# A change to a kernel

A Trainium2 kernel in raw Bass. Each change is traced through the code before it is run; then its result is given, and at the end why.

## The inputs

From the reference program:

~~~python
kernel_name = 'mk_lm_tower_d2_tok_ids256_r4_262116'
~~~

The reference program's inputs, by name, type and shape:

~~~text
x: int32 [16, 128]
L0_tok_emb: float32 [64, 128]
L0_tok_W_upd: float32 [128, 128]
L0_tok_b_upd: float32 [128]
L0_tok_W_f: float32 [128, 128]
L0_tok_b_f: float32 [128]
L0_tok_decay_param: float32 [1]
L0_tok_norm_g: float32 [128]
L0_tok_norm_b: float32 [128]
L0_tok_cms_ln_g: float32 [4, 128]
L0_tok_cms_ln_b: float32 [4, 128]
L0_tok_cms_W1: float32 [4, 128, 512]
L0_tok_cms_b1: float32 [4, 512]
L0_tok_cms_W2: float32 [4, 512, 128]
L0_tok_cms_b2: float32 [4, 128]
L0_tok_head_W: float32 [128, 64]
L0_tok_head_b: float32 [64]
L0_ffn_gate_w: float32 [64, 8]
L0_ffn_gate_b: float32 [8]
L0_ffn_w1: float32 [8, 64, 256]
L0_ffn_b1: float32 [8, 256]
L0_ffn_w2: float32 [8, 256, 64]
L0_ffn_b2: float32 [8, 64]
L1_attn_w_qkv: float32 [192, 64]
L1_attn_w_proj: float32 [64, 64]
L1_attn_b_proj: float32 [64]
L1_attn_rel_bias: float32 [127]
L1_ffn_router_w1: float32 [64, 32]
L1_ffn_router_b1: float32 [32]
L1_ffn_router_w2: float32 [32, 6]
L1_ffn_router_b2: float32 [6]
L1_ffn_expert_w1: float32 [6, 64, 64]
L1_ffn_expert_b1: float32 [6, 64]
L1_ffn_expert_w2: float32 [6, 64, 64]
L1_ffn_expert_b2: float32 [6, 64]
L1_ffn_expert_w3: float32 [6, 64, 64]
L1_ffn_expert_b3: float32 [6, 64]
~~~

## The kernel

This version passes the check below. Parts that the changes do not touch are left out, as marked.

~~~python
from contextlib import ExitStack
import numpy as np
import concourse.bass as bass
from concourse import mybir
F32 = mybir.dt.float32
F16 = mybir.dt.float16
I32 = mybir.dt.int32
U32 = mybir.dt.uint32
ALU = mybir.AluOpType
ACT = mybir.ActivationFunctionType
AX = mybir.AxisListType.X
P = 128
# ... lines 13 to 16 left out
class Ring:
    def __init__(self, banks, filled, freed):
        self.banks, self.filled, self.freed = banks, filled, freed
        self.at, self.readers = {}, []
    def add(self, key, reader):
        self.at[key] = len(self.readers)
        self.readers.append(reader)
    def bank(self, key):
        return self.banks[self.at[key] % len(self.banks)]
    def number(self, key):
        return self.at[key] + 1
    def wait_free(self, pe, key):
        before = self.at[key] - len(self.banks)
        if before >= 0:
            reader = self.readers[before]
            pe.wait_ge(self.freed[reader], self.readers[:before + 1].count(reader))
    def wait_read(self, eng, key):
        reader = self.readers[self.at[key]]
        eng.wait_ge(self.freed[reader], self.readers[:self.at[key] + 1].count(reader))
def build(nc, a, out):
    NB, S = a["x"].shape
    V, D = a["L0_tok_emb"].shape
    L, _, FF = a["L0_tok_cms_W1"].shape
    FC = FF // P
    _, E, W = None, *a["L0_ffn_gate_w"].shape[::-1]
    EF = a["L0_ffn_w1"].shape[2]
    EC = EF // P
    T = NB * S
    NT = T // P
    GT = 4
    NG = NT // GT
    GN = GT * P
# ... lines 49 to 55 left out
    X, RH = a["L1_ffn_router_w1"].shape[0] and a["L1_ffn_expert_w1"].shape[0], a["L1_ffn_router_w1"].shape[1]
    XP = X // 2
    assert S == P and D == P and W == 64 and SLOTS % P == 0 and V == 64 and P == 2 * WS
    assert L == 4 and NG == 4
    STEP = [(0, 0), (0, 1), (0, 2), (0, 3), (1, 0), (1, 1), (1, 2), (2, 0), (2, 1), (1, 3), (3, 0), (3, 1),
            (2, 2), (2, 3), (3, 2), (3, 3)]
    NSTEP = len(STEP)
    AT = {lg: n for n, lg in enumerate(STEP)}
# ... lines 64 to 73 stand in the diff
        if n + 2 < NSTEP:
            i, g = STEP[n + 2]
            ahead = i == 0 or AT[i - 1, g] < n
            PLAN += [("turn", n + 2), ("down", n)] if ahead else [("down", n), ("turn", n + 2)]
        else:
            PLAN.append(("down", n))
# ... lines 80 to 83 left out
    for s in range(NT + LAG_A + LAG_P + 1):
        if s < NT:
            PLAN2.append(("scores", s))
        if s % GT == 1 and s // GT + 2 < NG:
            PLAN2.append(("returned", s // GT + 2))
        if 0 <= s - 1 < NT:
            PLAN2.append(("weights", s - 1))
# ... lines 91 to 111 left out
    with ExitStack() as ctx:
        def sb(name, shape, dt=F32):
            return ctx.enter_context(nc.sbuf_tensor(name, shape, dt))
        def sem(name):
# ... lines 116 to 124 left out
        rank6 = sb("rank6", [P, X])
# ... lines 126 to 146 left out
        decay = sb("decay", [P, 4])
# ... lines 148 to 189 left out
        keep_mem = scan_io[:, 0, :]
# ... lines 191 to 195 left out
        hn = sb("hn", [P, NG, GN])
        hT = sb("hT", [P, 2, GN])
        hp = sb("hp", [P, 2, 2, GN], F16)
        gT = sb("gT", [P, 2, FC, GN])
        assert T <= FC * GN
        tokens = gT[0:1, 0, :, :].rearrange("p c n -> p (c n)")[:, 0:T].bitcast(I32)
        tokens16 = gT[0:1, 1, :, :].rearrange("p c n -> p (c n)")[:, 0:T // 2].bitcast(F16)
        st = sb("st", [P, 2, GT, 6])
# ... lines 204 to 209 stand in the diff
        z0 = sb("z0", [P, NT, W + 1])
        z0T = sb("z0T", [W, 2, GN])
        zf = sb("zf", [P, 2, GT, W])
        zs = sb("zs", [P, NT, RW], F16)
        zT = sb("zT", [P, ZB, GN], F16)
        ex = sb("ex", [P, 2, GN])
# ... lines 216 to 246 left out
        yp = sb("yp", [P, GT, W])
        ya = sb("ya", [P, GT, W])
        yc = sb("yc", [P, GT, W])
        yn = sb("yn", [P, GT, W])
# ... lines 251 to 264 left out
        rhf = w2_flat[0:RH, NT * W:NT * W + 2 * GN].rearrange("p (b n) -> p b n", b=2)
        rhp = stream_flat[0:2 * RH, 2 * XP * GN:2 * XP * GN + GN].bitcast(F16).rearrange("p (b n) -> p b n", b=2)
        tl = sb("tl", [P, GT, X])
        tm = sb("tm", [P, GT])
        td = sb("td", [P, GT, X])
        te = sb("te", [P, GT, X])
# ... lines 271 to 277 stand in the diff
        tb = sb("tb", [P, GT])
        o1 = sb("o1", [P, GT, X])
        o2 = sb("o2", [P, GT, X])
        tdl = sb("tdl", [P, GT])
# ... lines 282 to 285 left out
        route = sb("route", [P, NT, X])
        h1T = scan_io[:, :, :].rearrange("p a n -> p (a n)")[:, 0:2 * XP * GN].rearrange("p (b q n) -> p b q n", b=2, q=XP)
        h2T = stream_flat[:, 0:2 * XP * GN].rearrange("p (b q n) -> p b q n", b=2, q=XP)
        res = w2_flat[:, 0:NT * W].rearrange("p (t w) -> p t w", t=NT)
        banks = [ctx.enter_context(nc.psum_tensor(f"bank{i}", [P, 512], F32)) for i in range(8)]
        wide = Ring(banks[0:4], sem("wide_filled"), {"act": sem("wide_freed_act"), "dve": sem("wide_freed_dve")})
        turn = Ring(banks[4:6], sem("turn_filled"), {"act": sem("turn_freed_act")})
        outp = Ring(banks[6:8], sem("outp_filled"), {"act": sem("outp_freed_act"), "dve": sem("outp_freed_dve")})
        turn.add("emb", "act")
        turn.add("rows", "act")
        outp.add("table", "dve")
# ... lines 297 to 303 stand in the diff
                    outp.add(("y", n - 2), "dve")
            if what == "turn":
# ... lines 306 to 310 left out
                outp.add(("o", n), "dve")
            if what == "prep" and n == 4:
# ... lines 313 to 328 stand in the diff
        XG = ST // 4
        for k in range(XG):
# ... lines 331 to 337 left out
        for what, n in PLAN2:
# ... lines 339 to 363 left out
            if what == "third":
                wide.add(("eo", *n), "dve")
        LNS, NEXT, HT, ZT = [], [], [], []
        for what, n in PLAN:
            if what == "front" and n >= 2:
                LNS += [("y", n - 2), ("c", AT[0, n - 2])]
                NEXT.append(AT[0, n - 2])
            if what == "turn":
                HT.append(("hT", n))
# ... lines 373 to 384 stand in the diff
                LNS.append(("a1", n))
            if what == "turn_a1":
                ZT.append(("a1", n))
            if what == "project":
                ZT.append(("oT", n))
                LNS.append(("f1", n))
            if what == "rows":
                ZT.append(("f1", n))
        ZT_LAST = {"f0": (outp, lambda g: ("gate", g)), "a1": (outp, lambda g: ("v", g)),
                   "oT": (outp, lambda g: ("proj", g)), "f1": (wide, lambda g: ("h1", g, XP - 1))}
        ZS = [k for k in LNS if k[0] == "f0"]
        for k in LNS:
            if k[0] == "a1":
                ZS.append(k)
            if k[0] == "f1":
                ZS += [("oT", k[1]), k]
        in_emb, in_tok, in_rows, in_wf, in_norm = map(sem, ["in_emb", "in_tok", "in_rows", "in_wf", "in_norm"])
        in_w1 = [sem(f"in_w1_{i}") for i in range(L)]
        in_w2 = [sem(f"in_w2_{i}") for i in range(L)]
        in_b2, in_head, in_gate, in_exp, in_att, in_x1, in_xbd = map(
            sem, ["in_b2", "in_head", "in_gate", "in_exp", "in_att", "in_x1", "in_xbd"])
        zero_rows, scattered, ye_out, stored = map(sem, ["zero_rows", "scattered", "ye_out", "stored"])
        rows_back = [sem(f"rows_back_{k}") for k in range(XG)]
        gathered = [sem(f"gathered_{g}") for g in range(NG)]
# ... lines 409 to 424 stand in the diff
        def bm(ap, n):
            return ap.unsqueeze(1).broadcast_to([ap.shape[0], n, ap.shape[1]])
# ... lines 427 to 430 left out
        def group(g):
            return slice(g * GT, (g + 1) * GT)
        block = ctx.enter_context(nc.Block())
        @block.sync
        def _(sp):
# ... lines 436 to 456 left out
            for i in range(2):
# ... lines 458 to 461 left out
                sp.dma_start(wst[half, C_X:C_N].rearrange("d (e f) -> d e f", e=X), a["L1_ffn_expert_w1"].rearrange("e d f -> d e f")).then_inc(in_x1, 16)
# ... lines 463 to 478 left out
            for g in range(NG):
                sp.dma_start(yg[:, group(g), :], ybuf[g * GN:(g + 1) * GN, :].rearrange("(t p) w -> p t w", p=P)).then_inc(gathered[g], 16)
            for g in range(NG):
                sp.wait_ge(res_ready, g + 1)
                sp.dma_start(out.rearrange("b s w -> s b w")[:, group(g), :], res[:, group(g), :]).then_inc(stored, 16)
            sp.wait_ge(stored, 16 * NG)
        @block.gpsimd
        def _(pool):
            steps = [0]
            def link(ins):
                steps[0] += 1
                ins.then_inc(pool_step, 1)
                pool.wait_ge(pool_step, steps[0])
            def signal(ins, s, value):
                ins.then_inc(s, 1)
                pool.wait_ge(s, value)
            link(nc.gpsimd.memset(ident[:, :], 0.0))
            signal(nc.gpsimd.affine_select(out=ident[:, :], in_=ident[:, :], compare_op=ALU.not_equal, fill=1.0, base=0,
                                           pattern=[[-1, P]], channel_multiplier=1), ident_ready, 1)
            for i in range(2):
# ... lines 499 to 504 stand in the diff
            signal(nc.gpsimd.memset(zeros, 0.0), zeros_ready, 1)
            nc.gpsimd.dma_start(xbuf[0:SLOTS, :].rearrange("(p k) w -> p (k w)", p=P), empty.bitcast(F16)).then_inc(zero_rows, 16)
# ... lines 507 to 534 left out
            def ln_root(key):
                k = LNS.index(key)
                pool.wait_ge(stats_ready, k + 1)
# ... lines 538 to 540 left out
            def add_b2(n):
                i, g = STEP[n]
                k = NEXT.index(n)
                pool.wait_ge(x_ready, k + 1)
                signal(nc.gpsimd.tensor_tensor(xb[:, group(g), :], x[:, group(g), :], bm(b2[:, i, :], GT), ALU.add), xb_ready, k + 1)
# ... lines 546 to 548 left out
            for what, n in PLAN:
                if what == "front" and n >= 2:
                    ln_root(("y", n - 2))
                    ln_root(("c", AT[0, n - 2]))
                    add_b2(AT[0, n - 2])
                if what == "down" and STEP[n][0] + 1 < L:
                    m = AT[STEP[n][0] + 1, STEP[n][1]]
                    ln_root(("c", m))
                    add_b2(m)
                if what == "head":
# ... lines 559 to 565 stand in the diff
                                                     in_=zs[:, t, :], in_offset=None).then_inc(scattered, 16)
            for e in range(E):
                pool.wait_ge(ye_ready, e + 1)
# ... lines 569 to 573 left out
            def low_values(g):
                pool.wait_ge(vf_ready, g + 1)
                v5 = vf[:, g % 2, :].rearrange("p (t h i d) -> p t h i d", t=2 * GT, h=HP, i=2)
                for i in range(2):
                    part = slice(i * WS, (i + 1) * WS)
                    at = slice(i * (HD + 1), i * (HD + 1) + HD)
                    signal(nc.gpsimd.tensor_tensor(vz[part, g % 2, 1, :, :, at], v5[part, :, :, i, :], vz[part, g % 2, 0, :, :, at], ALU.subtract),
                           vlo_ready, 2 * g + i + 1)
            def sub_max(t):
                pool.wait_ge(smx_ready, t + 1)
                if t >= 2:
                    pool.wait_ge(pexp_ready, t - 1)
                signal(nc.gpsimd.tensor_tensor(sd[:, t % 2, :, :], sm[:, t % 2, :, :], bc(smx[:, t % 2, :], WS), ALU.subtract), sd_ready, t + 1)
            def low_weights(t):
                pool.wait_ge(pexp_ready, t + 1)
# ... lines 589 to 603 left out
        def _(act):
            steps = [0]
            def link(ins):
                steps[0] += 1
                ins.then_inc(act_step, 1)
                act.wait_ge(act_step, steps[0])
# ... lines 610 to 614 left out
            load(rows[0:L, :], a["L0_tok_cms_ln_g"], in_rows)
            load(rows[L:2 * L, :], a["L0_tok_cms_ln_b"], in_rows)
# ... lines 617 to 624 left out
            for g in range(NG):
                c = slice(g * GN, (g + 1) * GN)
                copy(tokens16[:, c], tokens[:, c]).then_inc(tok16_ready, 1)
                if g == 0:
                    act.wait_ge(turn.filled, turn.number("emb"))
# ... lines 630 to 635 stand in the diff
            def wait_hT(k):
                if k >= 2:
                    kind, n = HT[k - 2]
                    if kind == "hT":
                        act.wait_ge(hp_ready, n + 1)
                    else:
                        act.wait_ge(outp.filled, outp.number(("head", n)))
            def zT_copy(key):
                i = ZT.index(key)
                act.wait_ge(turn.filled, turn.number(key))
                if i >= ZB:
                    kind, g = ZT[i - ZB]
# ... lines 648 to 655 stand in the diff
                    wait_hT(k)
                    if n >= 2:
                        act.wait_ge(wide.filled, wide.number(("h", n - 2, FC - 1)))
                    b, gain, shift = turn.bank(("hT", n))[:, :], cols[:, i:i + 1], cols[:, L + i:L + i + 1]
                    nc.scalar.activation(hp[:, n % 2, 0, :], b, ACT.Identity, bias=shift, scale=gain).then_inc(hi_ready, 1)
                    nc.scalar.activation(hT[:, k % 2, :], b, ACT.Identity, bias=shift, scale=gain).then_inc(turn.freed["act"], 1)
                if what == "up":
                    i = STEP[n][0]
                    for c in range(FC):
# ... lines 665 to 667 left out
                        nc.scalar.activation(gT[:, n % 2, c, :], wide.bank(("h", n, c))[:, :], ACT.Gelu, scale=1.0 / WS16,
                                             bias=cols[:, R_B1 + i * FC + c:R_B1 + i * FC + c + 1]).then_inc(wide.freed["act"], 1)
                if what == "prep" and n == 4:
                    for key, at, m in (("qkv_w", C_Q, 3 * W), ("proj_w", C_P, W)):
                        act.wait_ge(turn.filled, turn.number(key))
                        copy(wst[0:W, at:at + m], turn.bank(key)[0:W, 0:m])
# ... lines 674 to 694 stand in the diff
                nc.scalar.activation(gex[:, group(g), :], gd[:, group(g), :], ACT.Exp).then_inc(gex_ready, 1)
            for k in range(XG):
                act.wait_ge(turn.filled, turn.number(("xe", k)))
                copy(xeT[:, k * 512:(k + 1) * 512], turn.bank(("xe", k))[:, 0:GN // 2].bitcast(F16)).then_inc(turn.freed["act"], 1)
            for e in range(E):
# ... lines 700 to 702 left out
                nc.scalar.activation(hm[:, e % 2, 0, :], wide.bank(("em", e, 0))[:, 0:CAP], ACT.Relu,
                                     bias=e_b1s[:, e * EC:e * EC + 1]).then_inc(wide.freed["act"], 1)
            def qkv_copies(g):
# ... lines 706 to 711 left out
                last.then_inc(wide.freed["act"], 1)
# ... lines 713 to 717 left out
                last.then_inc(wide.freed["act"], 1)
# ... lines 719 to 725 left out
                copy(vf[:, g % 2, :], outp.bank(("v", g))[:, :], 1.0 / WS16).then_inc(vf_ready, 1)
                act.wait_ge(vf_ready, g + 1)
                act.sem_inc(outp.freed["act"], 1)
            def probs(t):
# ... lines 730 to 735 left out
                nc.scalar.activation(pp[:, t % 2, 0, :], src, ACT.Exp).then_inc(pexp_ready, 1)
            def probs_turned(t):
# ... lines 738 to 740 left out
                copy(pT[:, t % 2, :, :, :].rearrange("p a h q -> p (a h q)"), turn.bank(("pT", t))[:, :].bitcast(F16)).then_inc(turn.freed["act"], 1)
            act.wait_ge(parts_ready, 4)
            for what, n in PLAN2:
# ... lines 744 to 755 left out
                if what == "router":
# ... lines 757 to 762 left out
                    nc.scalar.activation(rhf[:, n % 2, :], rh, ACT.Relu, scale=1.0 / WS16, bias=r_b1[:, 0:1]).then_inc(wide.freed["act"], 1)
                if what == "first":
# ... lines 765 to 768 left out
                    nc.scalar.activation(h1T[:, g % 2, q, :], wide.bank(("h1", g, q))[:, :], ACT.Relu, scale=1.0 / WS16,
                                         bias=cols[:, R_X1 + q:R_X1 + q + 1]).then_inc(wide.freed["act"], 1)
                if what == "logits":
                    act.wait_ge(td_ready, n + 1)
                    nc.scalar.activation(te[:, :, :], td[:, :, :], ACT.Exp).then_inc(te_ready, 1)
                if what == "second" and n[1] == 0:
                    g = n[0]
                    act.wait_ge(wide.filled, wide.number(("h2", g, 0)))
                    if g >= 2:
                        act.wait_ge(wide.filled, wide.number(("eo", g - 2, GT - 1)))
                    nc.scalar.activation(h2T[:, g % 2, 0, :], wide.bank(("h2", g, 0))[:, :], ACT.Relu,
                                         bias=cols[:, R_X2:R_X2 + 1]).then_inc(wide.freed["act"], 1)
                if what == "choice":
                    act.wait_ge(tdl_ready, n + 1)
                    nc.scalar.activation(tex[:, :], tdl[:, :], ACT.Exp).then_inc(tex_ready, 1)
        @block.vector
        def _(dve):
            steps = [0]
            v = nc.vector
            def link(ins):
                steps[0] += 1
                ins.then_inc(dve_step, 1)
                dve.wait_ge(dve_step, steps[0])
            def ln_stats(key, src):
# ... lines 793 to 798 left out
                last.then_inc(stats_ready, 1)
                dve.wait_ge(stats_ready, k + 1)
# ... lines 801 to 806 left out
            def split_rows(key, src):
# ... lines 808 to 813 left out
                v.tensor_tensor(zs[:, group(g), W:2 * W], src, zs[:, group(g), 0:W], ALU.subtract).then_inc(zs_ready, 1)
# ... lines 815 to 819 left out
            def weight_pair(hi, lo, src, scale):
                link(v.tensor_scalar(hi, src, scale, None, ALU.mult))
                return v.scalar_tensor_tensor(out=lo, in0=src, scalar=scale, in1=hi, op0=ALU.mult, op1=ALU.subtract)
            dve.wait_ge(const_ready, 2)
# ... lines 824 to 827 left out
            link(v.tensor_scalar(etable[0:V, :], embf[:, :], TS16, None, ALU.mult))
            v.scalar_tensor_tensor(out=etable[V:2 * V, :], in0=embf[:, :], scalar=TS16, in1=etable[0:V, :],
                                   op0=ALU.mult, op1=ALU.subtract).then_inc(etable_ready, 1)
            dve.wait_ge(outp.filled, outp.number("table"))
            link(v.tensor_tensor(table0[:, :], outp.bank("table")[0:V, 0:D], b_upd[:, :], ALU.add))
            dve.sem_inc(outp.freed["dve"], 1)
            link(v.tensor_scalar(table1[:, :], table0[:, :], not_zero[:, 0:1], TS16, ALU.mult, ALU.mult))
            link(v.tensor_copy(table[0:V, :], table1[:, :]))
            v.tensor_tensor(table[V:2 * V, :], table1[:, :], table[0:V, :], ALU.subtract).then_inc(table_ready, 1)
# ... lines 837 to 850 stand in the diff
                dve.wait_ge(wide.filled, wide.number(("u", g)))
                v.tensor_tensor_scan(mems[:, c], keep_mem[:, c], wide.bank(("u", g))[:, :], 0.0, ALU.mult, ALU.add).then_inc(wide.freed["dve"], 1)
            def first_norm(g):
# ... lines 854 to 857 left out
                for j in range(GT):
                    last = v.scalar_tensor_tensor(out=ln_t[:, j, :], in0=y[:, j, :], scalar=mv[:, k % 2, j, 0:1], in1=norm_g[:, :],
                                                  op0=ALU.subtract, op1=ALU.mult)
                last.then_inc(outp.freed["dve"], 1)
                outp.wait_read(dve, ("y", g))
                dve.wait_ge(rstd_ready, k + 1)
                for j in range(GT):
                    last = v.scalar_tensor_tensor(out=x[:, g * GT + j, :], in0=ln_t[:, j, :], scalar=rstd[:, k % 2, j:j + 1],
                                                  in1=norm_b[:, :], op0=ALU.mult, op1=ALU.add)
                last.then_inc(x_ready, 1)
                dve.wait_ge(x_ready, g + 1)
                n = AT[0, g]
                ln_stats(("c", n), lambda j: x[:, g * GT + j, :])
                ln_norm(("c", n), lambda j: x[:, g * GT + j, :], lambda j: hn[:, g, j * P:(j + 1) * P]).then_inc(hn_ready, 1)
            def w1_pair(i):
                dve.wait_ge(in_w1[i], 16)
                weight_pair(w1p[:, 0, i, :], w1p[:, 1, i, :], w1[:, i, :], WS16).then_inc(w1_ready, 1)
            def turn_pair(n):
                k = HT.index(("hT", n))
                dve.wait_ge(hi_ready, n + 1)
                turn.wait_read(dve, ("hT", n))
                v.tensor_tensor(hp[:, n % 2, 1, :], hT[:, k % 2, :], hp[:, n % 2, 0, :], ALU.subtract).then_inc(hp_ready, 1)
            def front(s):
# ... lines 881 to 890 left out
            def prep(i):
# ... lines 892 to 900 left out
                weight_pair(wp[:, 0, c], wp[:, 1, c], wst[:, c], WS16).then_inc(prep_ready, 1)
# ... lines 902 to 906 left out
                if i == 5:
# ... lines 908 to 913 left out
                    last.then_inc(prep_ready, 1)
            def down(n):
# ... lines 916 to 918 left out
                v.tensor_tensor(x[:, group(g), :], outp.bank(("o", n))[:, :].rearrange("p (t d) -> p t d", t=GT), xb[:, group(g), :],
                                ALU.add).then_inc(x_ready, 1)
                dve.wait_ge(x_ready, NG + n + 1)
                dve.sem_inc(outp.freed["dve"], 1)
                if i + 1 < L:
                    m = AT[i + 1, g]
                    ln_stats(("c", m), lambda j: x[:, g * GT + j, :])
                    ln_norm(("c", m), lambda j: x[:, g * GT + j, :], lambda j: hn[:, g, j * P:(j + 1) * P]).then_inc(hn_ready, 1)
            def head(g):
                dve.wait_ge(in_head, 32)
                dve.wait_ge(outp.filled, outp.number(("head", g)))
                link(v.tensor_tensor(h[:, group(g), :], outp.bank(("head", g))[:, 0:GT * W].rearrange("p (t w) -> p t w", t=GT),
                                     bm(head_b[:, :], GT), ALU.add))
                dve.sem_inc(outp.freed["dve"], 1)
                ln_stats(("a0", g), lambda j: h[:, g * GT + j, :])
                ln_norm(("a0", g), lambda j: h[:, g * GT + j, :], lambda j: z0[:, g * GT + j, 0:W]).then_inc(z0_ready, 1)
            def context(g):
# ... lines 936 to 942 left out
                dve.sem_inc(outp.freed["dve"], 1)
                ln_rows(("f0", g))
            def gate(g):
                t = group(g)
                dve.wait_ge(in_gate, 32)
                dve.wait_ge(outp.filled, outp.number(("gate", g)))
                lg = outp.bank(("gate", g))[:, 0:GT * E].rearrange("p (t e) -> p t e", t=GT)
                link(v.scalar_tensor_tensor(out=glog[:, t, :], in0=lg, scalar=1.0 / WS16, in1=bm(gate_b[:, :], GT), op0=ALU.mult, op1=ALU.add))
                dve.sem_inc(outp.freed["dve"], 1)
                link(v.tensor_reduce(gm[:, t], glog[:, t, :], AX, ALU.max))
                v.tensor_tensor(gd[:, t, :], glog[:, t, :], bc(gm[:, t], E), ALU.subtract).then_inc(gd_ready, 1)
# ... lines 954 to 956 left out
                v.tensor_tensor(goh[:, t, :], bm(rank8[:, :], GT), bc(gbest[:, t], E), ALU.is_equal).then_inc(goh_ready, 1)
                link(v.tensor_scalar(base[:, t], gbest[:, t], -float(CAP), float(E * CAP - 1), ALU.mult, ALU.add))
                link(v.tensor_tensor(slot[:, t], base[:, t], trash[:, t], ALU.subtract))
            def place(g):
# ... lines 961 to 964 left out
                dve.sem_inc(outp.freed["dve"], 1)
# ... lines 966 to 989 left out
            for g in range(NG):
                t = group(g)
                dve.wait_ge(gex_ready, g + 1)
# ... lines 993 to 999 left out
            for e in range(E + 1):
                if e < E:
# ... lines 1002 to 1004 left out
                    v.tensor_scalar(hm[:, e % 2, 1, :], wide.bank(("em", e, 1))[:, 0:CAP], e_b1s[:, e * EC + 1:e * EC + 2], 0.0,
                                    ALU.add, ALU.max).then_inc(wide.freed["dve"], 1)
                if e >= 1:
# ... lines 1008 to 1011 left out
                    if q % 2 == 0:
                        whole, part, pt, m0 = slice(t, t + 2), slice(0, R), t + 2, 0
                    else:
                        whole, part, pt, m0 = slice(t + 3, t + 5), slice(P - R, P), t + 2, 1
                    v.scalar_tensor_tensor(out=ye[part, pt, :], in0=y[part, 2 - 2 * m0, :], scalar=1.0 / WS16, in1=e_b2[part, q, :], op0=ALU.mult, op1=ALU.add)
                    v.scalar_tensor_tensor(out=ye[:, whole, :], in0=y[:, m0:m0 + 2, :], scalar=1.0 / WS16, in1=bm(e_b2[:, q, :], 2),
                                           op0=ALU.mult, op1=ALU.add).then_inc(ye_ready, 1)
                    dve.wait_ge(ye_ready, q + 1)
                    dve.sem_inc(outp.freed["dve"], 1)
            def returned(g):
# ... lines 1022 to 1030 stand in the diff
                link(v.tensor_tensor(h[:, t, :], h[:, t, :], yc[:, :, :], ALU.add))
                ln_rows(("a1", g))
            def biased(t):
# ... lines 1034 to 1037 left out
                v.scalar_tensor_tensor(out=sm[:, t % 2, :, :], in0=s3, scalar=float(HD) ** -0.5, in1=bm(relb[:, :], H1),
                                       op0=ALU.mult, op1=ALU.add).then_inc(wide.freed["dve"], 1)
                wide.wait_read(dve, ("s1", t))
                v.tensor_reduce(smx[:, t % 2, :], sm[:, t % 2, :, :], AX, ALU.max).then_inc(smx_ready, 1)
            def heads_out(t):
# ... lines 1043 to 1046 left out
                for w in range(2):
                    part = slice(w * WS, (w + 1) * WS)
                    last = v.reciprocal(r[part], av[part, w, :, :, HD])
                link(last)
                for w in range(2):
                    part = slice(w * WS, (w + 1) * WS)
                    last = v.tensor_tensor(o[part, g % 2, j, :].rearrange("p (h i d) -> p h i d", h=HP, i=2), av[part, w, :, :, 0:HD],
                                           r[part].unsqueeze(3).broadcast_to([WS, HP, 2, HD]), ALU.mult)
                last.then_inc(outp.freed["dve"], 1)
# ... lines 1056 to 1058 left out
            def projected(g):
                dve.wait_ge(outp.filled, outp.number(("proj", g)))
                link(v.scalar_tensor_tensor(out=h[:, group(g), :], in0=outp.bank(("proj", g))[:, 0:GT * W].rearrange("p (t w) -> p t w", t=GT),
# ... lines 1062 to 1073 stand in the diff
                if what == "scores":
                    biased(n)
                if what == "applied":
# ... lines 1077 to 1079 left out
                if what == "router":
# ... lines 1081 to 1083 left out
                    v.tensor_tensor(rhp[RH:2 * RH, n % 2, :], rhf[:, n % 2, :], rhp[0:RH, n % 2, :], ALU.subtract).then_inc(rlo_ready, 1)
                if what == "logits":
                    dve.wait_ge(outp.filled, outp.number(("rl", n)))
                    lg = outp.bank(("rl", n))[:, 0:GT * X].rearrange("p (t e) -> p t e", t=GT)
                    link(v.scalar_tensor_tensor(out=tl[:, :, :], in0=lg, scalar=1.0 / WS16, in1=bm(r_b2[:, :], GT), op0=ALU.mult, op1=ALU.add))
# ... lines 1089 to 1103 stand in the diff
                    v.tensor_scalar(h2T[:, g % 2, q, :], wide.bank(("h2", g, q))[:, :], cols[:, R_X2 + q:R_X2 + q + 1], 0.0, ALU.add, ALU.max).then_inc(wide.freed["dve"], 1)
                if what == "shares":
                    dve.wait_ge(tex_ready, n + 1)
                    link(v.tensor_scalar(tw0[:, :], tex[:, :], 1.0, None, ALU.add))
                    link(v.reciprocal(tw1[:, :], tw0[:, :]))
                    link(v.tensor_tensor(tw2[:, :], tw1[:, :], tex[:, :], ALU.mult))
                    link(v.tensor_tensor(o1[:, :, :], o1[:, :, :], bc(tw1[:, :], X), ALU.mult))
                    link(v.tensor_tensor(o2[:, :, :], o2[:, :, :], bc(tw2[:, :], X), ALU.mult))
                    v.tensor_tensor(route[:, group(n), :], o1[:, :, :], o2[:, :, :], ALU.add).then_inc(route_ready, 1)
                if what == "third":
                    g, j = n
# ... lines 1115 to 1129 stand in the diff
                return nc.tensor.matmul(o_, l_, r_, start=start, stop=stop)
            def turns(key, srcs, width):
                turn.wait_free(pe, key)
                for j, src in enumerate(srcs):
                    last = nc.tensor.transpose(turn.bank(key)[0:width, j * P:j * P + src.shape[0]], src, ident[0:src.shape[0], 0:src.shape[0]])
                last.then_inc(turn.filled, 1)
# ... lines 1136 to 1141 left out
            def weights(a0, a1):
                return [wp[:, i, a0:a1] for i in range(2)]
# ... lines 1144 to 1150 left out
            def front(s):
                if s < NG:
                    pe.wait_ge(tok16_ready, s + 1)
                    pe.wait_ge(const_ready, 1)
                    wide.wait_free(pe, ("tok", s))
                    mm(wide.bank(("tok", s))[:, :], ones16[0:1, :], tokens16[:, s * GN:(s + 1) * GN]).then_inc(wide.filled, 1)
                if 1 <= s <= NG:
                    g = s - 1
                    pe.wait_ge(table_ready, 1)
                    pe.wait_ge(hot_ready, s)
                    wide.wait_free(pe, ("u", g))
                    mm(wide.bank(("u", g))[:, :], table[:, :], onehot[:, g * GN:(g + 1) * GN]).then_inc(wide.filled, 1)
                if s >= 2:
                    g = s - 2
                    pe.wait_ge(etable_ready, 1)
# ... lines 1166 to 1174 left out
            def up(n):
                i, g = STEP[n]
                pe.wait_ge(hi_ready, n + 1)
                pe.wait_ge(w1_ready, i + 1)
# ... lines 1179 to 1185 left out
                pe.wait_ge(hp_ready, n + 1)
# ... lines 1187 to 1204 left out
            def turn_rows(key):
                pe.wait_ge(zs_ready, ZS.index(key) + 1)
                turns16(key, [zs[:, key[1] * GT + j, 0:2 * W] for j in range(GT)])
            for what, n in PLAN:
                if what == "front":
                    front(n)
                if what == "turn":
                    g = STEP[n][1]
                    pe.wait_ge(hn_ready, NEXT.index(n) + 1)
                    turns(("hT", n), [hn[:, g, j * P:(j + 1) * P] for j in range(GT)], P)
# ... lines 1215 to 1218 left out
                if what == "prep" and n == 4:
                    pe.wait_ge(in_att, 64)
                    pe.wait_ge(parts_ready, 1)
                    turns("qkv_w", [qkv_rows[:, 0, :], qkv_rows[0:W, 1, :]], W)
# ... lines 1223 to 1241 stand in the diff
                        q = z0T[:, n % 2, j * P:(j + 1) * P]
                        last = mm(wide.bank(("s0", n))[:, j * P:(j + 1) * P], q, q)
                    last.then_inc(wide.filled, 1)
                if what == "context":
                    wide.wait_read(pe, ("s0", n))
                    outp.wait_free(pe, ("ctx", n))
# ... lines 1248 to 1255 stand in the diff
                    hi, lo = weights(0, E)
                    for j in range(GT):
                        b = outp.bank(("gate", n))[:, j * E:(j + 1) * E]
# ... lines 1259 to 1261 left out
                if what == "place":
# ... lines 1263 to 1266 left out
                    last = mm(cnt, tri[:, :], goh[:, group(g), :], stop=False)
                    for t in range(g * GT + GT - 1):
                        j = max(0, t - g * GT + 1)
                        last = mm(cnt[:, j:GT, :], ones16[:, :], bm(goh[:, t, :], GT - j), start=False, stop=(t == g * GT + GT - 2))
# ... lines 1271 to 1275 left out
            pe.wait_ge(prep_ready, 4)
# ... lines 1277 to 1319 left out
            pe.wait_ge(prep_ready, 7)
            pe.wait_ge(parts_ready, 4)
            for what, n in PLAN2:
# ... lines 1323 to 1331 left out
                if what == "turned":
                    pe.wait_ge(pexp_ready, n + 1)
# ... lines 1334 to 1382 left out
                if what == "third":
# ... lines 1384 to 1386 left out
                    wide.wait_free(pe, ("eo", g, j))
# ... lines 1388 to 1415 left out
~~~

## The check

Each version is built for the chip and then run in the instruction-level simulator with its race detector on. The run must end, and the outputs must be finite and agree with the reference within bounds. A version can fail by a data race, a semaphore race, a deadlock, NaN or inf, wrong values, a read of memory that it has not written, or a refusal by the build. The simulator fills memory that was never written with NaN and refuses most reads of bytes that still belong to an earlier tile. The race detector takes semaphore waits and drains, with what follows from them, as order. Queue order serves between TensorE's matmuls and transposes, except in the row-tile case below; on another engine it does not order a compute instruction's write after an earlier compute instruction's read, whatever the distance. It also counts as data races, when nothing orders them, two engines on one PSUM bank and 32-partition quadrant, reads included; two matmuls from different row tiles of one tiling mode into one bank and quadrant; and two Pool instructions in which different Q7 cores both read or both write the same 16 partitions, the cores being counted from each operand's start partition. A wait on an engine's compute instruction covers its earlier compute instructions. Most reads of SBUF or PSUM bytes last written under another tensor's name are refused, padding included.

## Change 1, to the kernel above

~~~diff
--- before.py
+++ after.py
@@ -64,10 +64,11 @@
     PLAN = [("front", 0), ("front", 1), ("w1", 0), ("front", 2), ("turn", 0), ("front", 3), ("up", 0), ("front", 4), ("turn", 1),
             ("front", 5)]
     EXTRA = {0: [("w1", 1)], 1: [("w1", 2)], 2: [("w1", 3)], 3: [("prep", 0)], 4: [("prep", 1)], 5: [("prep", 2)], 6: [("prep", 3)], 7: [("prep", 4)], 8: [("prep", 5)],
-             11: [("head", 0)], 12: [("head", 1)], 13: [("score", 0), ("score", 1)],
-             14: [("context", 0), ("context", 1), ("head", 2)],
-             15: [("gate", 0), ("head", 3), ("gate", 1), ("score", 2), ("place", 0), ("score", 3), ("place", 1),
-                  ("context", 2), ("context", 3), ("gate", 2), ("gate", 3), ("place", 2), ("place", 3)]}
+             11: [("xturn", 0), ("head", 0)], 12: [("xturn", 1), ("head", 1), ("zturn", 0), ("score", 0)],
+             13: [("zturn", 1), ("context", 0), ("score", 1), ("fturn", 0), ("context", 1), ("gate", 0)],
+             14: [("fturn", 1), ("xturn", 2), ("place", 0), ("scatter", 0), ("gate", 1), ("head", 2)],
+             15: [("place", 1), ("scatter", 1), ("xturn", 3), ("head", 3), ("zturn", 2), ("score", 2), ("zturn", 3), ("score", 3), ("context", 2), ("context", 3),
+                  ("fturn", 2), ("gate", 2), ("fturn", 3), ("place", 2), ("scatter", 2), ("gate", 3), ("place", 3), ("scatter", 3)]}
     for n in range(NSTEP):
         if n + 1 < NSTEP:
             PLAN.append(("up", n + 1))
@@ -204,6 +205,7 @@
         mv = sb("mv", [P, 2, GT, 2])
         ve = sb("ve", [P, 2, GT])
         rstd = sb("rstd", [P, 2, GT])
+        one = sb("one", [P, 1])
         neg_half = sb("neg_half", [P, GT])
         h = sb("h", [P, NT, W])
         ZB = 4
@@ -271,7 +273,8 @@
         tsum = sb("tsum", [P, GT])
         trs = sb("trs", [P, GT])
         tp = sb("tp", [P, GT, X])
-        m1 = sb("m1", [P, GT])
+        shares = sb("shares", [P, 2, X, W])
+        chosen = sb("chosen", [P, 2, GT, W])
         m2 = sb("m2", [P, GT])
         teq = sb("teq", [P, GT, X])
         tv = sb("tv", [P, GT, X])
@@ -297,7 +300,7 @@
         for what, n in PLAN:
             if what == "front":
                 if n < NG:
-                    wide.add(("tok", n), "dve")
+                    wide.add(("tok", n), "act")
                 if 1 <= n <= NG:
                     wide.add(("u", n - 1), "dve")
                 if n >= 2:
@@ -313,16 +316,19 @@
                 turn.add("qkv_w", "act")
                 turn.add("proj_w", "act")
                 outp.add("relb", "act")
+            if what == "xturn":
+                turn.add(("xT", n), "act")
+            if what == "zturn":
+                turn.add(("a0", n), "act")
+            if what == "fturn":
+                turn.add(("f0", n), "act")
             if what == "head":
-                turn.add(("xT", n), "act")
                 outp.add(("head", n), "dve")
             if what == "score":
-                turn.add(("a0", n), "act")
                 wide.add(("s0", n), "act")
             if what == "context":
                 outp.add(("ctx", n), "dve")
             if what == "gate":
-                turn.add(("f0", n), "act")
                 outp.add(("gate", n), "dve")
             if what == "place":
                 outp.add(("pos", n), "dve")
@@ -373,12 +379,13 @@
             if what == "down" and STEP[n][0] + 1 < L:
                 NEXT.append(AT[STEP[n][0] + 1, STEP[n][1]])
                 LNS.append(("c", NEXT[-1]))
+            if what == "xturn":
+                HT.append(("xT", n))
             if what == "head":
-                HT.append(("xT", n))
                 LNS.append(("a0", n))
             if what == "context":
                 LNS.append(("f0", n))
-            if what == "gate":
+            if what == "fturn":
                 ZT.append(("f0", n))
         for what, n in PLAN2:
             if what == "returned":
@@ -409,16 +416,16 @@
         pool_step, ident_ready, const_ready, zeros_ready, xb_ready, rstd_ready, sd_ready, plo_ready, vlo_ready, parts_ready = map(
             sem, ["pool_step", "ident_ready", "const_ready", "zeros_ready", "xb_ready", "rstd_ready", "sd_ready",
                   "plo_ready", "vlo_ready", "parts_ready"])
-        dve_step, stats_ready, table_ready, etable_ready, hot_ready, w1_ready, x_ready, hn_ready, hp_ready, prep_ready = map(
-            sem, ["dve_step", "stats_ready", "table_ready", "etable_ready", "hot_ready", "w1_ready", "x_ready",
+        dve_step, decay_ready, stats_ready, table_ready, etable_ready, hot_ready, w1_ready, x_ready, hn_ready, hp_ready, prep_ready = map(
+            sem, ["dve_step", "decay_ready", "stats_ready", "table_ready", "etable_ready", "hot_ready", "w1_ready", "x_ready",
                   "hn_ready", "hp_ready", "prep_ready"])
         z0_ready, zs_ready, goh_ready, gd_ready, idx_ready, ids_back, ye_ready, km_ready, smx_ready, o_ready = map(
             sem, ["z0_ready", "zs_ready", "goh_ready", "gd_ready", "idx_ready", "ids_back", "ye_ready", "km_ready",
                   "smx_ready", "o_ready"])
         td_ready, tdl_ready, route_ready, rlo_ready, res_ready = map(
             sem, ["td_ready", "tdl_ready", "route_ready", "rlo_ready", "res_ready"])
-        act_step, hi_ready, tok16_ready, cols_ready, decay_exp, gex_ready, turned_w, vf_ready, pexp_ready, rh_ready, te_ready, tex_ready = map(
-            sem, ["act_step", "hi_ready", "tok16_ready", "cols_ready", "decay_exp", "gex_ready", "turned_w", "vf_ready",
+        act_step, keep_ready, hi_ready, tok16_ready, cols_ready, decay_exp, gex_ready, turned_w, vf_ready, pexp_ready, rh_ready, te_ready, tex_ready = map(
+            sem, ["act_step", "keep_ready", "hi_ready", "tok16_ready", "cols_ready", "decay_exp", "gex_ready", "turned_w", "vf_ready",
                   "pexp_ready", "rh_ready", "te_ready", "tex_ready"])
         def bc(ap, n):
             return ap.unsqueeze(2).broadcast_to([ap.shape[0], ap.shape[1], n])
@@ -499,6 +506,7 @@
                 link(nc.gpsimd.iota(iota_v[i * V:(i + 1) * V, :], pattern=[[0, 1]], base=0, channel_multiplier=1))
             signal(nc.gpsimd.memset(ones16[:, :], 1.0), const_ready, 1)
             signal(nc.gpsimd.memset(neg_half[:, :], -0.5), const_ready, 2)
+            signal(nc.gpsimd.memset(one[:, :], 1.0), const_ready, 3)
             link(nc.gpsimd.memset(empty, 0.0))
             link(nc.gpsimd.iota(empty_i[:, :], pattern=[[1, ST]], base=T, channel_multiplier=ST))
             link(nc.gpsimd.tensor_copy(empty.rearrange("p (t w) -> p t w", t=ST)[:, :, RW // 2 - 1], empty_i[:, :]))
@@ -559,7 +567,7 @@
                     ln_root(("a0", n))
                 if what == "context":
                     ln_root(("f0", n))
-                if what == "place":
+                if what == "scatter":
                     pool.wait_ge(idx_ready, n + 1)
                     for t in range(n * GT, (n + 1) * GT):
                         nc.gpsimd.indirect_dma_start(out=xbuf[:, :], out_offset=bass.IndirectOffsetOnAxis(ap=idx_s[:, t:t + 1], axis=0),
@@ -630,6 +638,15 @@
                     copy(embT[:, :], turn.bank("emb")[:, 0:V]).then_inc(turn.freed["act"], 1)
                     act.wait_ge(in_wf, 32)
                     nc.scalar.activation(decay[:, 0:1], decay_in[:, :], ACT.Exp, scale=-1.0).then_inc(decay_exp, 1)
+            act.wait_ge(const_ready, 3)
+            act.wait_ge(decay_ready, 1)
+            def keep(g):
+                c = slice(g * GN, (g + 1) * GN)
+                act.wait_ge(wide.filled, wide.number(("tok", g)))
+                link(nc.scalar.activation(keep_mem[:, c], wide.bank(("tok", g))[:, :], ACT.Relu, scale=-1.0, bias=one[:, 0:1]))
+                act.wait_ge(hot_ready, g + 1)
+                act.sem_inc(wide.freed["act"], 1)
+                nc.scalar.activation(keep_mem[:, c], keep_mem[:, c], ACT.Identity, scale=decay[:, 3:4], bias=decay[:, 2:3]).then_inc(keep_ready, 1)
             act.wait_ge(turn.filled, turn.number("rows"))
             copy(cols[:, :], turn.bank("rows")[:, 0:NR]).then_inc(turn.freed["act"], 1)
             turn.wait_read(act, "rows")
@@ -648,8 +665,9 @@
                     ring, job = ZT_LAST[kind]
                     act.wait_ge(ring.filled, ring.number(job(g)))
                 copy(zT[:, i % ZB, :], turn.bank(key)[:, 0:GN // 2].bitcast(F16)).then_inc(turn.freed["act"], 1)
-            scored = []
             for what, n in PLAN:
+                if what == "front" and n < NG:
+                    keep(n)
                 if what == "turn":
                     i, k = STEP[n][0], HT.index(("hT", n))
                     act.wait_ge(turn.filled, turn.number(("hT", n)))
@@ -674,21 +692,22 @@
                         copy(wst[W:P, at:at + m], turn.bank(key)[0:W, 0:m]).then_inc(turn.freed["act"], 1)
                     act.wait_ge(outp.filled, outp.number("relb"))
                     copy(relb[:, :], outp.bank("relb")[:, 0:WS]).then_inc(outp.freed["act"], 1)
-                if what == "head":
+                if what == "xturn":
                     k = HT.index(("xT", n))
                     act.wait_ge(turn.filled, turn.number(("xT", n)))
                     wait_hT(k)
                     copy(hT[:, k % 2, :], turn.bank(("xT", n))[:, :]).then_inc(turn.freed["act"], 1)
-                if what == "score":
+                if what == "zturn":
                     act.wait_ge(turn.filled, turn.number(("a0", n)))
                     if n >= 2:
                         act.wait_ge(wide.filled, wide.number(("s0", n - 2)))
                     copy(z0T[:, n % 2, :], turn.bank(("a0", n))[0:W, :]).then_inc(turn.freed["act"], 1)
+                if what == "score":
                     act.wait_ge(wide.filled, wide.number(("s0", n)))
                     if n >= 2:
                         act.wait_ge(outp.filled, outp.number(("ctx", n - 2)))
                     nc.scalar.activation(ex[:, n % 2, :], wide.bank(("s0", n))[:, :], ACT.Exp, scale=float(W) ** -0.5).then_inc(wide.freed["act"], 1)
-                if what == "gate":
+                if what == "fturn":
                     zT_copy(("f0", n))
             for g in range(NG):
                 act.wait_ge(gd_ready, g + 1)
@@ -837,14 +856,12 @@
             dve.wait_ge(decay_exp, 1)
             link(v.tensor_scalar(decay[:, 1:2], decay[:, 0:1], 1.0, None, ALU.add))
             link(v.reciprocal(decay[:, 2:3], decay[:, 1:2]))
-            link(v.tensor_scalar(decay[:, 3:4], decay[:, 2:3], -1.0, None, ALU.add))
+            v.tensor_scalar(decay[:, 3:4], decay[:, 2:3], -1.0, 1.0, ALU.mult, ALU.add).then_inc(decay_ready, 1)
             def one_hot(g):
                 c = slice(g * GN, (g + 1) * GN)
                 dve.wait_ge(wide.filled, wide.number(("tok", g)))
                 v.tensor_scalar(onehot[:, c], wide.bank(("tok", g))[:, :], iota_vf[:, 0:1], None, ALU.is_equal).then_inc(hot_ready, 1)
-                v.tensor_scalar(keep_mem[:, c], wide.bank(("tok", g))[:, :], 1.0, decay[:, 3:4], ALU.min, ALU.mult).then_inc(wide.freed["dve"], 1)
-                wide.wait_read(dve, ("tok", g))
-                link(v.tensor_scalar(keep_mem[:, c], keep_mem[:, c], 1.0, None, ALU.add))
+                dve.wait_ge(keep_ready, g + 1)
                 link(v.memset(keep_mem[:, c].rearrange("p (t s) -> p t s", s=P)[:, :, 0:1], 0.0))
             def memory(g):
                 c = slice(g * GN, (g + 1) * GN)
@@ -1022,9 +1039,8 @@
                 t = group(g)
                 dve.wait_ge(gathered[g], 16)
                 link(v.tensor_tensor(yp[:, :, :], yg[:, t, :], bc(pk[:, t], W), ALU.mult))
-                v.tensor_scalar(ya[:, :, :], yp[:, :, :], 0.0, None, ALU.max)
-                link(v.tensor_scalar(yc[:, :, :], yp[:, :, :], 0.0, None, ALU.min))
-                link(v.tensor_tensor(yn[:, :, :], ya[:, :, :], yc[:, :, :], ALU.add))
+                link(v.tensor_scalar(ya[:, :, :], yp[:, :, :], 0.0, None, ALU.max))
+                link(v.scalar_tensor_tensor(out=yn[:, :, :], in0=yp[:, :, :], scalar=0.0, in1=ya[:, :, :], op0=ALU.min, op1=ALU.add))
                 v.tensor_scalar(yfin[:, :, :], yn[:, :, :], 0.0, 0.0, ALU.mult, ALU.is_equal)
                 link(v.tensor_scalar(yc[:, :, :], yn[:, :, :], CLIP, -CLIP, ALU.min, ALU.max))
                 link(v.copy_predicated(yc[:, :, :], yfin[:, :, :], yn[:, :, :]))
@@ -1062,12 +1078,6 @@
                                             scalar=1.0 / WS16, in1=h[:, group(g), :], op0=ALU.mult, op1=ALU.add))
                 dve.sem_inc(outp.freed["dve"], 1)
                 ln_rows(("f1", g))
-            def first_highest(pr, top, hot):
-                link(v.tensor_reduce(top[:, :], pr[:, :, :], AX, ALU.max))
-                link(v.tensor_tensor(teq[:, :, :], pr[:, :, :], bc(top[:, :], X), ALU.is_equal))
-                link(v.tensor_tensor(tv[:, :, :], teq[:, :, :], bm(rank6[:, :], GT), ALU.mult))
-                link(v.tensor_reduce(tb[:, :], tv[:, :, :], AX, ALU.max))
-                link(v.tensor_tensor(hot[:, :, :], bm(rank6[:, :], GT), bc(tb[:, :], X), ALU.is_equal))
             for what, n in PLAN2:
                 if what == "returned":
                     returned(n)
@@ -1089,15 +1099,21 @@
                     dve.sem_inc(outp.freed["dve"], 1)
                     link(v.tensor_reduce(tm[:, :], tl[:, :, :], AX, ALU.max))
                     v.tensor_tensor(td[:, :, :], tl[:, :, :], bc(tm[:, :], X), ALU.subtract).then_inc(td_ready, 1)
+                    dve.wait_ge(td_ready, n + 1)
+                    link(v.scalar_tensor_tensor(out=tv[:, :, :], in0=td[:, :, :], scalar=0.0, in1=bm(rank6[:, :], GT), op0=ALU.is_equal, op1=ALU.mult))
+                    link(v.tensor_reduce(tb[:, :], tv[:, :, :], AX, ALU.max))
+                    link(v.tensor_tensor(o1[:, :, :], bm(rank6[:, :], GT), bc(tb[:, :], X), ALU.is_equal))
                 if what == "choice":
                     dve.wait_ge(te_ready, n + 1)
-                    link(v.tensor_reduce(tsum[:, :], te[:, :, :], AX, ALU.add))
-                    link(v.reciprocal(trs[:, :], tsum[:, :]))
-                    link(v.tensor_tensor(tp[:, :, :], te[:, :, :], bc(trs[:, :], X), ALU.mult))
-                    first_highest(tp, m1, o1)
-                    link(v.scalar_tensor_tensor(out=tp[:, :, :], in0=o1[:, :, :], scalar=-4.0, in1=tp[:, :, :], op0=ALU.mult, op1=ALU.add))
-                    first_highest(tp, m2, o2)
-                    v.tensor_tensor(tdl[:, :], m2[:, :], m1[:, :], ALU.subtract).then_inc(tdl_ready, 1)
+                    v.tensor_reduce(tsum[:, :], te[:, :, :], AX, ALU.add)
+                    link(v.scalar_tensor_tensor(out=tp[:, :, :], in0=o1[:, :, :], scalar=-4.0, in1=te[:, :, :], op0=ALU.mult, op1=ALU.add))
+                    v.reciprocal(trs[:, :], tsum[:, :])
+                    link(v.tensor_reduce(m2[:, :], tp[:, :, :], AX, ALU.max))
+                    link(v.tensor_tensor(teq[:, :, :], tp[:, :, :], bc(m2[:, :], X), ALU.is_equal))
+                    v.scalar_tensor_tensor(out=tdl[:, :], in0=m2[:, :], scalar=-1.0, in1=trs[:, :], op0=ALU.add, op1=ALU.mult).then_inc(tdl_ready, 1)
+                    link(v.tensor_tensor(tv[:, :, :], teq[:, :, :], bm(rank6[:, :], GT), ALU.mult))
+                    link(v.tensor_reduce(tb[:, :], tv[:, :, :], AX, ALU.max))
+                    link(v.tensor_tensor(o2[:, :, :], bm(rank6[:, :], GT), bc(tb[:, :], X), ALU.is_equal))
                 if what == "second" and n[1] > 0:
                     g, q = n
                     dve.wait_ge(wide.filled, wide.number(("h2", g, q)))
@@ -1115,15 +1131,13 @@
                     t = g * GT + j
                     dve.wait_ge(route_ready, g + 1)
                     dve.wait_ge(wide.filled, wide.number(("eo", g, j)))
-                    for e in range(X):
-                        ins = v.scalar_tensor_tensor(out=res[:, t, :], in0=wide.bank(("eo", g, j))[:, e * W:(e + 1) * W], scalar=route[:, t, e:e + 1],
-                                                     in1=h[:, t, :] if e == 0 else res[:, t, :], op0=ALU.mult, op1=ALU.add)
-                        if e < X - 1:
-                            link(ins)
-                    ins.then_inc(wide.freed["dve"], 1)
+                    v.tensor_tensor(shares[:, j % 2, :, :], wide.bank(("eo", g, j))[:, 0:X * W].rearrange("p (e w) -> p e w", e=X),
+                                    bc(route[:, t, :], W), ALU.mult).then_inc(wide.freed["dve"], 1)
+                    wide.wait_read(dve, ("eo", g, j))
+                    last = v.tensor_reduce(chosen[:, g % 2, j, :], shares[:, j % 2, :, :].rearrange("p e w -> p w e"), AX, ALU.add)
                     if j == GT - 1:
-                        wide.wait_read(dve, ("eo", g, j))
-                        dve.sem_inc(res_ready, 1)
+                        link(last)
+                        v.tensor_tensor(res[:, group(g), :], chosen[:, g % 2, :, :], h[:, group(g), :], ALU.add).then_inc(res_ready, 1)
         @block.tensor
         def _(pe):
             def mm(o_, l_, r_, start=True, stop=True):
@@ -1223,19 +1237,21 @@
                     turns("proj_w", [proj_rows[:, :]], W)
                     outp.wait_free(pe, "relb")
                     mm(outp.bank("relb")[:, 0:WS], flip[:, :, :].rearrange("r w q -> r (w q)"), relb_up[:, :]).then_inc(outp.filled, 1)
+                if what == "xturn":
+                    pe.wait_ge(x_ready, NG + AT[L - 1, n] + 1)
+                    turns(("xT", n), [x[:, n * GT + j, :] for j in range(GT)], P)
                 if what == "head":
                     pe.wait_ge(in_head, 32)
-                    pe.wait_ge(x_ready, NG + AT[L - 1, n] + 1)
-                    turns(("xT", n), [x[:, n * GT + j, :] for j in range(GT)], P)
                     turn.wait_read(pe, ("xT", n))
                     outp.wait_free(pe, ("head", n))
                     k = HT.index(("xT", n))
                     for j in range(GT):
                         last = mm(outp.bank(("head", n))[:, j * W:(j + 1) * W], hT[:, k % 2, j * P:(j + 1) * P], head_w[:, :])
                     last.then_inc(outp.filled, 1)
-                if what == "score":
+                if what == "zturn":
                     pe.wait_ge(z0_ready, n + 1)
                     turns(("a0", n), [z0[:, n * GT + j, 0:W] for j in range(GT)], W)
+                if what == "score":
                     turn.wait_read(pe, ("a0", n))
                     wide.wait_free(pe, ("s0", n))
                     for j in range(GT):
@@ -1248,8 +1264,9 @@
                     for j in range(GT):
                         last = mm(outp.bank(("ctx", n))[:, j * (W + 1):(j + 1) * (W + 1)], ex[:, n % 2, j * P:(j + 1) * P], z0[:, n * GT + j, :])
                     last.then_inc(outp.filled, 1)
+                if what == "fturn":
+                    turn_rows(("f0", n))
                 if what == "gate":
-                    turn_rows(("f0", n))
                     pe.wait_ge(prep_ready, 1)
                     zt = z_turned(("f0", n))
                     outp.wait_free(pe, ("gate", n))
~~~

### Trace

1. Hunks in order.
 - PLAN/EXTRA: some score, context, gate and place work moves earlier, with new items "xturn", "zturn", "fturn" and "scatter".
 - New SBUF tensors `one`, `shares` and `chosen`; `m1` is removed.
 - The `wide` ring's reader of `("tok", n)` goes from "dve" to "act".
 - Ring and list building: `turn.add`, HT and ZT move to the new items.
 - New semaphores `decay_ready` and `keep_ready`.
 - Pool: memset of `one` (const_ready 3); the scatters move from "place" to "scatter".
 - ScalarE: new `keep(g)`, called at "front"; xturn/zturn/fturn are split out.
 - VectorE: `decay[:, 3:4]` becomes 1 - d; `one_hot` loses its keep arithmetic; `returned`, the router choice and "third" are rewritten; `res_ready` is now raised by an instruction.
 - TensorE: the transposes are split out.

2. EXTRA order and deadlock. With STEP, AT[3,0]=10, AT[3,1]=11, AT[3,2]=14, AT[3,3]=15. TensorE's xturn 0 at n=11 waits `x_ready` for 4+10+1=15, raised by down(10), which is earlier in PLAN. xturn 2 at 14 waits 19, raised by down(14). Lines 80 to 83, which place EXTRA after the downs, are left out. HT's tail reads hT13, xT0, hT14, xT1, hT15, xT2, xT3. In `wait_hT`, xT1 therefore looks at xT0 (head 0 filled), xT2 at xT1 (head 1 filled) and xT3 at hT15 (hp_ready 16). Each of these is produced by an earlier PLAN item, so no cycle shows.

3. Can zturn, score and context block one another? At 13 TensorE does zturn 1, context 0, score 1, fturn 0, context 1, gate 0. Context 0 waits for ScalarE's exp of s0 0, which is at 12. fturn 0 waits for `zs_ready`, fed by VectorE's context(0) and Pool's `ln_root(("f0", 0))`, both in order before it. ScalarE's zturn 2 waits for s0 0 filled, and score 2 for ctx 0 filled, both long past. The rings are appended in the same PLAN order that the engines walk.

4. Scatter. Pool waits `idx_ready, n + 1`, and place(n) precedes scatter(n) for all four n: (14,14), (15,15), and twice more within 15. place 0 needs only goh 0, from gate 0 at 13. place 3 comes after gate 3. The wait for `zero_rows` is on an unseen line.

5. Reader count of the tok banks. `wide.add(("tok", n), "act")` puts tok 0 to 3 ahead of the first up's h banks in ScalarE's count, and `keep(n)` runs at front 0 to 3, all before up 0. The release is `act.sem_inc(wide.freed["act"], 1)` after `link(...)` of the Relu and `act.wait_ge(hot_ready, g + 1)`, so both readers have finished when the bank returns. The count closes.

6. Who reads the tok bank now, and when? ScalarE in `keep(g)`:
 `act.wait_ge(wide.filled, wide.number(("tok", g)))`, then `activation(keep_mem[:, c], wide.bank(("tok", g))[:, :], ACT.Relu, ...)`.
 VectorE in `one_hot(g)`:
 `dve.wait_ge(wide.filled, wide.number(("tok", g)))`, then `v.tensor_scalar(onehot[:, c], wide.bank(("tok", g))[:, :], ...).then_inc(hot_ready, 1)`.
 Take g=0: the bank is banks[0], and both engines wait for filled ≥ 1. Both reads cover all 128 partitions and 512 columns, hence every quadrant. The question is what separates the two reads.

7. Candidate orders for step 6.
 - `act.wait_ge(hot_ready, g + 1)` stands after the Relu, so it guards the bank release and the second activation, not the Relu.
 - `dve.wait_ge(keep_ready, g + 1)` stands after the is_equal, so it guards the memset.
 - `act.wait_ge(decay_ready, 1)` puts the Relu behind VectorE's decay work, which precedes one_hot(0).
 - From the other side, `keep_ready` g is raised before keep(g+1)'s Relu, so VectorE's wait for it cannot order that Relu.
 - A VectorE wait for `keep_ready` g+1 ahead of is_equal would be circular, because that signal needs hot_ready g+1.
 - The Relu's own increment goes only to `act_step`, and no printed VectorE line waits for that.
 Nothing orders the two reads, at g=0 or at g=1, 2, 3. Lines 881 to 890 of VectorE's front are left out, but they are not part of the change. The Trainium skill's PSUM page says that two different engines on one bank and quadrant collide even when both only read, and the check counts that as a data race. The old code had both reads on VectorE alone.

8. Values of `keep`. Relu(1 - tok) is 1 for token 0 and 0 otherwise; times (1-d) plus d this gives 1 or d, which equals the old min(tok,1)*(d-1)+1. `one` is written by Pool under const_ready 3, which ScalarE awaits. `decay_ready` depends on `decay_exp`, which ScalarE raises in its earlier g=0 trip, so the start does not lock up.

9. "third". Is `shares[:, j % 2]` overwritten at j+2 before the reduce of j has read it? At j+1 `wide.wait_read(dve, ("eo", g, j))` waits on VectorE's own product instruction, which is later than the reduce of j and so covers it. At j=3 `link(last)` covers all four reduces before `res` is formed. The reduce over a permuted view is an SBUF read with dim 0 untouched.

10. Router. td is 0 exactly at the maximum, so o1 matches first_highest on the top entry. te there is 1, so (m2-1)*trs is the old m2-m1. `tsum` is read by reciprocal after a link that covers it. Whether logits n+1 can rewrite o1 before shares n uses it depends on the PLAN2 lines left out, and that stays open. In `returned`, min(yp,0)+ya equals the old sum, with `ya` linked.

11. Weighing. Steps 2 to 5, 8 and 9 show no failure. Step 10 leaves one possible fault on unseen lines. Step 6 is certain on every schedule, in the first front: ScalarE's Relu and VectorE's is_equal read the same tok bank after the same wait, with no edge between them. The forecast is a data race reported on that PSUM bank, ahead of any value check.

Verdict before the run: it fails with a data race (chance of passing: 4 in 100).

### Result

The version failed with a data race.

~~~text
PsumBankConflict: PSUM bank conflict (core 0): Activation READ(bank0) and the earlier DVE READ(bank0) both use PSUM bank 0, partitions 0-31, and nothing orders them: the earlier instruction is DVE instruction #13 and engine Activation is only synchronized with DVE instructions through #12.
Prior Instruction I-1403 : DVE TensorScalarPtr wait:S[wide_filled]>=1 out=[dt.float16@onehot_set:[[2048, 128], [1, 512]]] in=[dt.float32@bank0_set:[[512, 128], [1, 512]], dt.float32@iota_vf_set:[[1, 128], [1, 1]]] op0=AluOpType.is_equal reverse0=False op1=AluOpType.bypass reverse1=False apply_transpose=False is_tensor_scalar_addr=False is_scalar_tensor_tensor=False is_tensor_tensor_scan=False negate_second_output=False  update:S[hot_ready]++1
Current Instruction I-738 : ACT Activation wait:S[wide_filled]>=1 out=[dt.float32@scan_io_set:[[4096, 128], [1, 512]]] in=[dt.float32@bank0_set:[[512, 128], [1, 512]], dt.float32@one_set:[[1, 128], [1, 1]], -1, 0] func=ActivationFunctionType.Relu  update:S[act_step]++1
~~~

## Trying a fix

Steps 6 and 7 found this fault. In the message the Activation instruction is the Relu of `keep(0)` and DVE instruction #13 is the `is_equal` of `one_hot(0)`, both reading bank0 after `wide_filled` reaches 1; ScalarE is synchronized with DVE only through #12. A repair must put `hot_ready` ahead of the Relu.

~~~diff
--- before.py
+++ after.py
@@ -644,6 +644,6 @@
                 c = slice(g * GN, (g + 1) * GN)
                 act.wait_ge(wide.filled, wide.number(("tok", g)))
+                act.wait_ge(hot_ready, g + 1)
                 link(nc.scalar.activation(keep_mem[:, c], wide.bank(("tok", g))[:, :], ACT.Relu, scale=-1.0, bias=one[:, 0:1]))
-                act.wait_ge(hot_ready, g + 1)
                 act.sem_inc(wide.freed["act"], 1)
                 nc.scalar.activation(keep_mem[:, c], keep_mem[:, c], ACT.Identity, scale=decay[:, 3:4], bias=decay[:, 2:3]).then_inc(keep_ready, 1)
~~~

`hot_ready` at g + 1 is raised by the `is_equal` itself, so the Relu now follows that read for all four groups. The bank is still released after both reads. ScalarE already needed the same signal before leaving `keep(g)`, and `is_equal` never waits for the Relu, so no cycle or count is added. The remaining risk is a fault that the early stop hid, such as the lifetime of `o1` between `logits` and `shares`, which rests on left-out plan lines. Chance of passing: 83 in 100.

The patched version passed the check.

The run confirms the order for all four token groups in the simulator; the patched version was not run on a chip. The patch cures the fault: within a group it forbids the overlap of the two reads and fixes `is_equal` as the first. "A repair must put `hot_ready` ahead of the Relu" is too strict, since a VectorE wait ahead of `is_equal` for a signal raised by that group's Relu would also order the reads. "`is_equal` never waits for the Relu" holds within one group only: `one_hot(g)` waits for `keep_ready` at g + 1, so the next group's `is_equal` comes after this group's Relu.

## Why change 1 failed

The deciding rule is in the check and in the Trainium skill's PSUM page: two engines on one bank and 32-partition quadrant collide, reads included. Before the change both reads were VectorE's, so no second engine read the bank. By that page a chip would raise `PSUM_COLLISION`, with colliding reads mostly returning wrong data, whenever the two reads overlap in time. The overlap on a chip is likely, not run.

The trace in hindsight. The forecast was right, and by the true cause. Steps 6 and 7 decided it. Step 7's "at g=1, 2, 3" was not shown by the failing run, which stopped at g = 0. Steps 2, 4 and 7 touch left-out lines and say so. Step 10's doubt about `o1` being rewritten before "shares" rests on left-out PLAN2 lines; the patched version changes nothing there, so its pass settles that doubt for the simulator.

To carry over. When a change moves one of two reads of a PSUM bank to another engine, and both touch the same 32-partition quadrant, check that one read is ordered after the other, in either direction. A wait that stands only before the bank's release does not do this.
